# A change to a kernel

A Trainium2 kernel in raw Bass. Each change is traced through the code before it is run; then its result is given, and at the end why.

## The inputs

The reference program's inputs, by name, type and shape:

~~~text
x: float32 [6250, 32]
src: int32 [100000]
dst: int32 [100000]
edge_attr3_2x32: float32 [100000, 2, 32]
edge_attr_2: float32 [100000, 2]
edge_attr_3: float32 [100000, 3]
L0_gnn_W1a: float32 [32, 64]
L0_gnn_b1a: float32 [64]
L0_gnn_W2a: float32 [64, 64]
L0_gnn_b2a: float32 [64]
L0_gnn_W1b: float32 [64, 64]
L0_gnn_b1b: float32 [64]
L0_gnn_W2b: float32 [64, 32]
L0_gnn_b2b: float32 [32]
L1_gnn_W1: float32 [32, 32]
L1_gnn_b1: float32 [32]
L1_gnn_W2s: float32 [32, 64]
L1_gnn_b2s: float32 [64]
L1_gnn_W2d: float32 [32, 64]
L1_gnn_b2d: float32 [64]
L1_gnn_attn: float32 [1, 2, 32]
L2_gnn_weight: float32 [4, 4, 32, 32]
L3_gnn_stn1_w: float32 [125, 1, 64]
L3_gnn_stn1_b: float32 [64]
L3_gnn_stn2_w: float32 [125, 64, 64]
L3_gnn_stn2_b: float32 [64]
L3_gnn_stn3_w: float32 [64, 64]
L3_gnn_stn3_b: float32 [64]
L3_gnn_stn4_w: float32 [64, 3]
L3_gnn_stn4_b: float32 [3]
L3_gnn_conv_w: float32 [125, 32, 32]
L3_gnn_conv_b: float32 [32]
~~~

## The kernel

This version passes the check below. Parts that the changes do not touch are left out, as marked.

~~~python
from contextlib import ExitStack, contextmanager
import concourse.bass as bass
import concourse.mybir as mybir
import numpy as np
F32 = mybir.dt.float32
BF16 = mybir.dt.bfloat16
I32 = mybir.dt.int32
ALU = mybir.AluOpType
ACT = mybir.ActivationFunctionType
AX = mybir.AxisListType
N, E = 6250, 100000
D_IN, D_HID, HEADS = 32, 64, 2
K3 = 125
P = 128
# ... lines 15 to 17 left out
LO = 128
NB = -(-N // LO)
KEYS = NB + 1
NN = NB * LO
LAST = N - (NB - 1) * LO
T = 8
G = 104
QUADS = G // 4
# ... lines 26 to 29 left out
SLO, DLO, UV, UVW, SRC, DST, DPOS, HEAD = 0, 1, 2, 4, 7, 8, 9, 10
S_W = HEAD + D_HID
D_W = S_W + 3 * D_IN // 2
NODE = DLO
# ... lines 34 to 39 left out
    def sem(self, name):
        s = self.nc.alloc_semaphore(name=f"{name}_{self.nc.next_id()}")
        self.made.append(s)
        return s
    def sems(self, *names):
        return [self.sem(n) for n in names]
@contextmanager
def phase(nc):
    ph = Phase(nc)
    with ExitStack() as ctx:
        ph.ctx = ctx
# ... lines 51 to 55 left out
        self.eng, self.sem, self.n = eng, sem, 0
    def after(self, ins):
        ins.then_inc(self.sem, 1)
        self.n += 1
        self.eng.wait_ge(self.sem, self.n)
# ... lines 61 to 66 left out
    def again(self):
        self.eng.sem_clear(self.sem)
        self.n = 0
# ... lines 70 to 72 left out
        self.of = [ph.sems(f"{name}{b}a", f"{name}{b}b") for b in range(buffers)]
        self.seen = ph.sem("paced")
# ... lines 75 to 81 left out
    def wait(self, eng, b, groups):
        eng.wait_ge(self.of[b][0], groups * (16 * self.HALF))
        eng.sem_inc(self.seen, 1)
        eng.wait_ge(self.of[b][1], groups * (16 * self.HALF))
# ... lines 86 to 88 left out
        self.of = sb(k, ph, "spare", [LO, T, self.WIDTH])
        self.cleared, self.seen = ph.sems("cleared", "spared")
    def begin(self, pool):
        pool.sem_inc(self.cleared, T // 2)
    def again(self, pool, g, t):
        if t % (T // 2) == 0:
            pool.sem_inc(self.seen, 1)
            pool.wait_ge(self.cleared, g * (T // 2) + (t + T // 2) // 2)
            pool.sem_inc(self.seen, 1)
# ... lines 98 to 100 left out
def sb(k, ph, name, shape, dt=F32):
    ctx = ph.ctx if ph is not None else k.ctx
    return ctx.enter_context(k.nc.sbuf_tensor(f"{name}_{k.nc.next_id()}", shape, dt))
def pb(k, ph, name, shape, dt=F32):
    return ph.ctx.enter_context(k.nc.psum_tensor(f"{name}_{k.nc.next_id()}", shape, dt))
def dram(k, name, shape, dt=F32):
    return k.nc.dram_tensor(f"{name}_{k.nc.next_id()}", shape, dt).ap()
# ... lines 108 to 127 left out
def across(ap, n=128):
    return ap.unsqueeze(0).broadcast_to([n, ap.shape[0]])
def window(ap, offset, dims):
    return bass.AP(ap.tensor, ap.offset + offset, [list(ap.ap[0]), *[list(d) for d in dims]])
def last(ap, n):
    return ap.unsqueeze(len(ap.shape)).broadcast_to([*ap.shape, n])
def tiles(g):
    return bass.ds(g * T, T)
def load_blocks(k, eng, table, g):
    eng.reg_load(k.registers[eng.engine], table[0:1, bass.ds(g * T + LEAD, T)])
def block_of(k, eng, t):
    return eng.snap(k.registers[eng.engine][t], min_val=0, max_val=NB - 1)
def blocks_of(k, eng):
    return [block_of(k, eng, t) for t in range(T)]
def at_block(ap, v):
    return ap[:, bass.ds(v, 1), :].rearrange("p a f -> p (a f)")
# ... lines 144 to 148 left out
    def __init__(self, k, ph, rows=None):
        self.k = k
        self.rows = sb(k, ph, "rows", [LO, T, LO], BF16) if rows is None else rows
        self.of = pb(k, ph, "column16", [LO, LO, T], BF16)
# ... lines 153 to 164 left out
def one_hot(dve, out, column16, lo):
    return dve.tensor_tensor(out, column16, mid(lo, LO), ALU.is_equal)
def constants_phase(k, weights, x):
    nc = k.nc
    k.column = sb(k, None, "column", [LO, LO])
    k.column_less = sb(k, None, "column_less", [LO, 8])
    k.lane = sb(k, None, "lane", [LO, 1])
    k.eighth = sb(k, None, "eighth", [LO, 1])
    k.ident = sb(k, None, "ident", [LO, LO])
    k.ident16 = sb(k, None, "ident16", [LO, LO], BF16)
# ... lines 175 to 183 left out
        made, own, cleared, loaded = ph.sems("made", "own", "cleared", "loaded")
        with nc.Block() as block:
            @block.gpsimd
            def _(pool):
                nc.gpsimd.iota(col_i[:], pattern=[[1, LO]], base=0, channel_multiplier=0).then_inc(made, 1)
                nc.gpsimd.iota(lane_i[:], pattern=[[1, 1]], base=0, channel_multiplier=1).then_inc(made, 1)
                nc.gpsimd.iota(diff_i[:], pattern=[[1, LO]], base=0, channel_multiplier=-1).then_inc(made, 1)
# ... lines 191 to 225 left out
        self.of = stn2_w, conv_w, tent_w
# ... lines 227 to 234 left out
        stn2_w, conv_w, tent_w = self.of
# ... lines 236 to 251 left out
        now = bass.ds(i * self.step, self.step)
# ... lines 253 to 273 left out
    def one_hots(self, k, dve, g, b, column=None):
        column = k.column[:, 0:KEYS] if column is None else column
        at = self.key[:, bass.ds(g * T, T), :].rearrange("p t a -> p (t a)")
# ... lines 277 to 280 left out
def fill_rows(eng, rows, tile, sem, n, count=1):
    parts = rows.rearrange("(n p t) f -> n p (t f)", p=LO, t=FILL)[bass.ds(n, count)].rearrange("n p f -> p n f")
    of = tile[:].rearrange("p t f -> p (t f)")
# ... lines 284 to 293 left out
        loaded, own, drawn, filled, hot, counted, cleared, weighed = ph.sems(
            "loaded", "own", "drawn", "filled", "hot", "counted", "cleared", "weighed")
# ... lines 296 to 298 left out
            def _(sp):
                sp.wait_ge(cleared, 1)
                for n, of in enumerate((src, dst)):
                    edge_loads(sp, raw[n], of, 1, loaded)
                for to, of, width in ((uv_s, uv, 2), (uvw_s, uvw, 3)):
                    edge_loads(sp, to[:].rearrange("p t f -> p (t f)"), of.rearrange("e f -> (e f)"), width, loaded)
                sp.wait_ge(loaded, 128)
                k.table_w.load(sp, weighed)
                sp.wait_ge(weighed, 16 * TableWeights.LOADS)
            @block.scalar
            def _(act):
                act.wait_ge(drawn, 1)
                for n in range(FILLS):
                    fill_rows(act, s_rows, empty, filled, n)
                act.wait_ge(loaded, 128)
                nc.scalar.copy(s.head[:, :, UV:UVW], uv_s[:])
                nc.scalar.copy(s.head[:, :, UVW:SRC], uvw_s[:])
                act.wait_ge(filled, 16 * FILLS)
# ... lines 317 to 356 left out
    rows = G
# ... lines 358 to 364 left out
        numbered, own, ready, stored, loaded, cleared = ph.sems(
            "numbered", "own", "ready", "stored", "loaded", "cleared")
        with nc.Block() as block:
            @block.gpsimd
            def _(pool):
                nc.gpsimd.iota(tile_i[:], pattern=[[1, T]], base=0, channel_multiplier=T).then_inc(numbered, 1)
# ... lines 371 to 397 left out
            def _(sp):
                sp.wait_ge(ready, 1)
                for n in range(2):
                    sp.dma_start(lists[n].rearrange("(p t) -> p t", t=T), found_i[:, n, :]).then_inc(stored, 16)
                sp.wait_ge(stored, 32)
                sp.wait_ge(cleared, 2)
                for n, to in enumerate((k.of_src, k.of_dst)):
                    sp.dma_start(to[:, LEAD:LEAD + G * T], lists[n].unsqueeze(0)).then_inc(loaded, 16)
                sp.wait_ge(loaded, 32)
# ... lines 407 to 419 left out
        hot, ranked, own, placed, headed, seen, fetched, drawn, filled, split, stored = ph.sems(
            "hot", "ranked", "own", "placed", "headed", "seen", "fetched", "drawn", "filled", "split", "stored")
# ... lines 422 to 542 left out
    def __init__(self, k, ph, count=T, room=None):
# ... lines 544 to 546 left out
        part = lambda first, width: room[:, first * count:(first + width) * count]
# ... lines 548 to 552 left out
    def cell(self, dve, c, at):
        frac, rest = self.side[:, :, 1, :], self.side[:, :, 0, :]
        c.after(dve.tensor_scalar(frac, at, 4.0, None, ALU.mult))
        floor_clipped(dve, c, frac, self.whole[:], (self.q_i[:], self.q[:], self.over[:]), 3)
        c.after(dve.tensor_tensor(frac, frac, self.whole[:], ALU.subtract))
        c.after(dve.tensor_scalar(rest, frac, -1.0, 1.0, ALU.mult, ALU.add))
    def index(self, dve, c, node, index):
        whole, flat = self.whole, self.flat[:]
        c.after(dve.tensor_scalar(self.upper[:], whole[:, :, 2], 1.5, 73.0, ALU.is_gt, ALU.mult))
        c.after(dve.tensor_tensor(self.upper[:], self.upper[:], whole[:, :, 2], ALU.add))
        for scale, of, more in ((10.0, node, whole[:, :, 0]), (5.0, flat, whole[:, :, 1]), (3.0, flat, self.upper[:])):
            c.after(dve.scalar_tensor_tensor(flat, of, scale, more, ALU.mult, ALU.add))
        c.after(dve.tensor_copy(index, flat))
    def corners(self, dve, c, weights):
        side, count = self.side, self.count
        c.after(dve.tensor_tensor(self.pair[:], last(side[:, :, :, 1], 2),
                                  side[:, :, :, 2].unsqueeze(2).broadcast_to([LO, count, 2, 2]), ALU.mult))
        c.after(dve.tensor_tensor(weights.rearrange("p t (a b) -> p t a b", a=2), last(side[:, :, :, 0], 4),
                                  self.pair[:].rearrange("p t b d -> p t (b d)").unsqueeze(2).broadcast_to([LO, count, 2, 4]), ALU.mult))
# ... lines 572 to 576 left out
        self.pos, self.cell, self.q, self.over = (sb(k, ph, n, [LO, count, 2]) for n in ("pos", "cell", "q", "over"))
        self.q_i = sb(k, ph, "q_i", [LO, count, 2], I32)
        self.tent = sb(k, ph, "tent", [LO, count, 2, 2])
        self.flat = sb(k, ph, "flat", [LO, count])
    def cells(self, dve, c, uv, node, index):
        q, over, cell, flat = self.q[:], self.over[:], self.cell[:], self.flat[:]
# ... lines 583 to 595 left out
    def corners(self, dve, c, weights):
        c.after(dve.tensor_tensor(weights.rearrange("p t (a b) -> p t a b", a=2), last(self.tent[:, :, :, 0], 2),
                                  self.tent[:, :, :, 1].unsqueeze(2).broadcast_to([LO, self.count, 2, 2]), ALU.mult))
def zeros(k):
    return mid(k.zero16[:], 4)
def clear_sums(k, acc_p, banks):
    for n in range(banks):
        m = k.nc.tensor.matmul(acc_p[:, n, :], k.zero16[:], zeros(k), start=True, stop=False)
    return m
# ... lines 605 to 611 left out
        row = [sb(k, ph, "row", [LO, T, D_W]) for _ in range(4)]
        hot16 = [sb(k, ph, "hot16", [LO, LO, T], BF16) for _ in range(2)]
        hot_s = [sb(k, ph, "hot_s", [LO, T, LO]) for _ in range(2)]
        turned_s = sb(k, ph, "turned_s", [LO, T, LO], BF16)
# ... lines 616 to 621 left out
        turned_p = pb(k, ph, "turned_p", [LO, T, LO], BF16)
        feat_p = pb(k, ph, "feat_p", [LO, T, LO])
        sum_p = [pb(k, ph, f"sum_p{b}", [LO, 2, 512]) for b in range(2)]
        hot, based, own, turned, copied, widened, picked, joined, summed, ready, seen = ph.sems(
            "hot", "based", "own", "turned", "copied", "widened", "picked", "joined", "summed", "ready", "seen")
        loaded = [ph.sem(f"loaded{b}") for b in range(4)]
# ... lines 628 to 633 left out
            def _(sp):
                with sp.Fori(0, QUADS) as i:
                    for b in range(4):
                        g = i * 4 + b
                        scattered.wait(sp, b, i)
                        sp.sem_inc(ready, 1)
                        sp.wait_ge(based, i * 4 + b)
                        sp.sem_inc(ready, 1)
                        sp.dma_start(row[b][:, :, 0:S_W], group(s_rows, g)).then_inc(loaded[b], 16)
# ... lines 643 to 742 left out
        row = [sb(k, ph, "row", [LO, T, D_W]) for _ in range(4)]
        hot_d = [sb(k, ph, "hot_d", [LO, LO, T], BF16) for _ in range(2)]
        acc_p = pb(k, ph, "acc_p", [LO, 7, 512])
        acc = acc_p[:].rearrange("p a (h f) -> p (a h) f", f=2 * D_IN)
        lo_now = [sb(k, ph, "lo_now", [LO, T], BF16) for _ in range(2)]
        column16 = columns(k, ph)
        hot, kept, summed, ready, seen, own = ph.sems("hot", "kept", "summed", "ready", "seen", "own")
        loaded = [ph.sem(f"loaded{b}") for b in range(4)]
        with nc.Block() as block:
            @block.sync
            def _(sp):
                with sp.Fori(0, QUADS) as i:
                    for b in range(4):
                        sp.wait_ge(summed, i * 4 + (b + 1))
                        sp.sem_inc(ready, 1)
                        sp.wait_ge(kept, i * 8 + (2 * b + 2))
                        sp.sem_inc(ready, 1)
                        sp.dma_start(row[b][:], group(d_rows, i * 4 + b)).then_inc(loaded[b], 16)
# ... lines 761 to 775 left out
            def _(act):
                act.sem_inc(kept, 8)
                with act.Fori(0, QUADS) as i:
                    for b in range(4):
                        act.wait_ge(loaded[b], i * 16 + 16)
                        act.sem_inc(seen, 1)
                        to = tiles(i * 4 + b)
                        nc.scalar.copy(k.lo_d[:, to], row[b][:, :, DLO]).then_inc(kept, 1)
                        nc.scalar.copy(k.src_d[:, to], row[b][:].bitcast(I32)[:, :, SRC]).then_inc(kept, 1)
# ... lines 785 to 807 left out
        self.bias = sb(k, ph, "bias", [onwards * self.C, 1] if across_nodes else [LO, self.C]) if self.biases else None
# ... lines 809 to 819 left out
        for of in self.biases:
# ... lines 821 to 828 left out
def dense_phase(k, src, K, layers, finish, behind=None, shelf=None):
    nc = k.nc
    S = len(layers) - 1
# ... lines 832 to 852 left out
        turned, back, taken, own, cleared, weighed, ready = ph.sems("turned", "back", "taken", "own", "cleared", "weighed", "ready")
        shelved, stored, storing = ph.sems("shelved", "stored", "storing")
        copied = [ph.sem(f"copied{s}") for s in range(S + 1)]
        made = [ph.sem(f"made{s}") for s in range(S)]
        lowered = [ph.sem(f"lowered{s}") for s in range(S)]
        exped = [ph.sem(f"exped{s}") for s in range(S)]
# ... lines 859 to 997 left out
        to = dest[:, first:first + count, :]
# ... lines 999 to 1003 left out
        now, over = slice(first, first + count), rest[:, 0:count, :]
        part = lambda n: to[:, now, n * C:(n + 1) * C]
# ... lines 1006 to 1013 left out
        to = dest[:, first:first + count, :]
# ... lines 1015 to 1019 left out
        to = dest[:, first:first + count, :]
# ... lines 1021 to 1026 left out
        own = ph.sem("own")
        with nc.Block() as block:
            @block.vector
            def _(dve):
                body(dve, Chain(dve, own), ph)
# ... lines 1032 to 1040 left out
        own, ready, rooted = ph.sems("own", "ready", "rooted")
# ... lines 1042 to 1056 left out
            def _(act):
                act.wait_ge(ready, 1)
                nc.scalar.activation(root[:], var[:], ACT.Sqrt).then_inc(rooted, 1)
def elu_phase(k, v, C, bias=None, degree=None):
# ... lines 1061 to 1063 left out
        own, ready, exped = ph.sems("own", "ready", "exped")
        with nc.Block() as block:
            @block.vector
            def _(dve):
                c = Chain(dve, own)
                mean_and_bias(dve, c, v, C, bias, degree, d)
                dve.tensor_scalar(low[:], v[:], 0.0, None, ALU.min).then_inc(ready, 1)
                dve.wait_ge(exped, 1)
                c.after(dve.tensor_scalar(v[:], v[:], 0.0, -1.0, ALU.max, ALU.add))
                dve.tensor_tensor(v[:], v[:], low[:], ALU.add)
            @block.scalar
            def _(act):
                act.wait_ge(ready, 1)
                nc.scalar.activation(low[:], low[:], ACT.Exp).then_inc(exped, 1)
# ... lines 1078 to 1086 left out
    def __init__(self, k, ph, src, K, weights, C, rows, side, wide, piece, table, tail=None, shared=False, banks=5, zs=2):
        self.k, self.src, self.K, self.C, self.rows, self.side = k, src, K, C, rows, side
        self.wide, self.step, self.tail, self.piece = wide, wide - 1, tail, piece
        self.cells = (side - 1) // self.step
# ... lines 1091 to 1105 left out
        self.now = [sb(k, ph, "now", [LO, 3, self.copies, K], BF16) for _ in range(2)]
        self.rest = [sb(k, ph, "rest", [LO, K]) for _ in range(2)]
        self.turned = [sb(k, ph, "turned", [LO, len(self.stacks), LO], BF16) for _ in range(2)]
        self.z = [sb(k, ph, "z", [LO, min(rows, piece * most) * self.cells * self.unit]) for _ in range(zs)]
        self.turned_p = pb(k, ph, "turned_p", [LO, 8, LO], BF16)
        self.made_p = [pb(k, ph, f"made_p{n}", [LO, 512]) for n in range(self.banks)]
        self.taken, self.seen, self.flipped, self.copied, self.made, self.weighed = ph.sems(
            "taken", "seen", "flipped", "copied", "made", "weighed")
        self.ready, self.waited, self.asked = ph.sems("ready", "waited", "asked")
# ... lines 1115 to 1119 left out
        for to, of in zip(self.weights, self.weights_of):
# ... lines 1121 to 1127 left out
        cells, unit = self.cells, self.unit
        to = self.flat[:, bass.ds(g, 1), :].rearrange("p a (c r u) -> p (a c) r u", c=cells, r=self.rows)
# ... lines 1130 to 1219 left out
            def _(sp):
                table.sync(sp)
                table.finish(sp)
# ... lines 1223 to 1242 left out
            def _(act):
                table.begin_copies(act)
                with act.Fori(0, NB // 2) as i:
                    for b in range(2):
                        table.scalar(act, i * 2 + b, b, i)
                table.scalar(act, NB - 1, 0, NB // 2, more=False)
# ... lines 1249 to 1258 left out
class PairTable:
    PAIRS, PARTS = NB // 2, 25
    STEPS = 2 * PARTS
    BANKS, ZS, PIECE = 4, 4, 5
# ... lines 1263 to 1363 left out
class Convolution:
    WIDE, SPAN, CELLS = 3, 20, 2
# ... lines 1366 to 1373 left out
class Indices:
# ... lines 1375 to 1381 left out
    def put_part(self, dve, of, part, b):
        dve.sem_inc(self.seen, 1)
        dve.tensor_copy(self.now[b][:], of[:, part * T:part * T + T]).then_inc(self.ready, 1)
# ... lines 1385 to 1402 left out
def second_sum_phase(k, table, dest, making):
    nc = k.nc
    with phase(nc) as ph:
        column16 = columns(k, ph)
        got = [sb(k, ph, "got", [LO, T, 3 * D_HID], BF16) for _ in range(4)]
        hot_d = [sb(k, ph, "hot_d", [LO, LO, T], BF16) for _ in range(2)]
        sum_p = [pb(k, ph, f"sum_p{b}", [LO, T, D_HID]) for b in range(2)]
        hot, summed, own, seen = ph.sems("hot", "summed", "own", "seen")
        gathered = Landings(ph, "gathered", 4)
        indices = Indices(k, ph, k.src_d)
        other = PairTable(k, ph, *making)
        spare = Spare(k, ph)
        with nc.Block() as block:
            @block.gpsimd
            def _(pool):
                spare.begin(pool)
                with pool.Fori(0, QUADS) as i:
                    for b in range(4):
                        pool.wait_ge(indices.ready, i * 4 + (b + 1))
                        pool.sem_inc(seen, 1)
                        gather(pool, got, table, indices, i, b, gathered, spare=spare)
            @block.vector
            def _(dve):
# ... lines 1426 to 1430 left out
                def group_of(i, b):
                    g, b2 = i * 4 + b, b % 2
                    one_hot(dve, hot_d[b2][:], column16[:], k.lo_d[:, tiles(g)]).then_inc(hot, 1)
                    load_blocks(k, dve, k.of_dst, g - 1)
                    now = blocks_of(k, dve)
                    dve.wait_ge(summed, g + 1)
# ... lines 1437 to 1451 left out
                dve.wait_ge(summed, G + 1)
# ... lines 1453 to 1456 left out
            def sums(pe, i, b):
                g, b2 = i * 4 + b, b % 2
                pe.wait_ge(hot, g + 1)
                gathered.wait(pe, b, i + 1)
# ... lines 1461 to 1464 left out
                m.then_inc(summed, 1)
            @block.sync
            def _(sp):
                other.sync(sp)
            @block.tensor
            def _(pe):
                nc.tensor.matmul(sum_p[1][:].rearrange("p t f -> p (t f)"), k.zero16[:], zeros(k),
                                 start=True, stop=True).then_inc(summed, 1)
# ... lines 1473 to 1475 left out
                with pe.Fori(0, other.PAIRS) as i:
                    for b in range(4):
# ... lines 1478 to 1480 left out
                        sums(pe, i, b)
                other.multiply(pe, other.PAIRS, range(other.PARTS), 1)
                for i in range(other.PAIRS, QUADS):
                    for b in range(4):
                        sums(pe, i, b)
            @block.scalar
            def _(act):
                other.scalar(act)
# ... lines 1489 to 1509 stand in the diff
        held_p = pb(k, ph, "held_p", [LO, 512])
# ... lines 1511 to 1521 stand in the diff
                with pool.Fori(0, QUADS) as i:
# ... lines 1523 to 1528 stand in the diff
                c = Chain(dve, own)
                column.begin(dve)
                cells(dve, c, 0)
# ... lines 1532 to 1599 stand in the diff
        self.C = C
    def corner(self, g, a, b, d, n):
        C, span = self.C, Convolution.SPAN
        return window(g[:], (a * 15 + b * 3 + d) * C, [(span * C, T), (C, n), (1, C)])
    PART = T // 2
    def some(self, g, part, at, dims):
        span = Convolution.SPAN
        return window(g[:], (part * self.PART * span + at) * self.C, dims)
    def part(self, dve, c, at, weights, msg, part):
        C, tile = self.C, (Convolution.SPAN * self.C, self.PART)
        now = slice(part * self.PART, (part + 1) * self.PART)
        for n in range(4):
            v = self.some(at, part, n // 2 * 15 + n % 2 * 3, [tile, (C, 2), (1, C)])
            m = dve.tensor_tensor(v, v, last(weights[:, now, 2 * n:2 * n + 2], C), ALU.mult)
        c.after(m)
        for a in range(2):
            to = self.some(at, part, a * 15, [tile, (3 * C, 2), (1, C)])
            m = dve.tensor_tensor(to, to, self.some(at, part, a * 15 + 1, [tile, (3 * C, 2), (1, C)]), ALU.add)
# ... lines 1618 to 1627 left out
def spline_phase(k, conv, dest):
    nc = k.nc
    C = conv.C
    with phase(nc) as ph:
        got = [sb(k, ph, "got", [LO, T, conv.SPAN * C]) for _ in range(4)]
        msg = [sb(k, ph, "msg", [LO, T, C]) for _ in range(4)]
        hot_s = [sb(k, ph, "hot_s", [LO, T, LO]) for _ in range(4)]
        hot16 = [sb(k, ph, "hot16", [LO, LO, T], BF16) for _ in range(4)]
        acc_p = pb(k, ph, "acc_p", [LO, 4, 512])
        acc = acc_p[:].rearrange("p a (h f) -> p (a h) f", f=C)
# ... lines 1638 to 1640 left out
        column = PsumColumns(k, ph, prod[:].bitcast(BF16)[:, :, 0:2, :].rearrange("p t c f -> p t (c f)"))
        hot, based, weighed, widened, summed, own, seen = ph.sems("hot", "based", "weighed", "widened", "summed", "own", "seen")
        gathered = Landings(ph, "gathered", 4)
        indices = Indices(k, ph, k.spline_i, 4)
        corners = Corners(C)
        spare = Spare(k, ph)
        with nc.Block() as block:
            @block.gpsimd
            def _(pool):
                spare.begin(pool)
                with pool.Fori(0, QUADS) as i:
                    for b in range(4):
                        pool.wait_ge(indices.ready, i * 4 + (b + 1))
                        pool.sem_inc(seen, 1)
                        if b == 0:
                            pool.wait_ge(summed, i * 4 + 2)
# ... lines 1657 to 1659 left out
            def _(dve):
# ... lines 1661 to 1664 left out
                dve.sem_inc(based, 2)
                with dve.Fori(0, QUADS) as i:
                    c.again()
                    for b in range(4):
                        g, b2 = i * 4 + b, b % 2
                        gathered.wait(dve, b, i + 1)
# ... lines 1671 to 1680 left out
            def _(act):
                with act.Fori(0, QUADS) as i:
                    for b in range(4):
                        g = i * 4 + b
                        act.wait_ge(based, g + 1)
                        nc.scalar.copy(weight[b % 2], k.spline_w[:, tiles(g), :]).then_inc(weighed, 1)
                        act.wait_ge(hot, g + 1)
                        nc.scalar.copy(hot_s[b][:], hot16[b][:].rearrange("p l t -> p t l")).then_inc(widened, 1)
            @block.tensor
            def _(pe):
                column.turn(pe)
                clear_sums(k, acc_p, 4).then_inc(summed, 6)
                with pe.Fori(0, QUADS) as i:
                    for b in range(4):
                        g = i * 4 + b
                        load_blocks(k, pe, k.of_src, g)
                        now = blocks_of(k, pe)
# ... lines 1698 to 1716 left out
def score_phase(k, table, feat, d_rows, a):
    nc = k.nc
    H = T * HEADS
    with phase(nc) as ph:
# ... lines 1721 to 1758 left out
        with nc.Block() as block:
            @block.sync
            def _(sp):
                with sp.Fori(0, QUADS) as i:
                    for b in range(4):
                        sp.wait_ge(stored[b], i * 32)
                        sp.sem_inc(fetched, 1)
                        sp.dma_start(prod[b][:], group(d_rows, i * 4 + b)[:, :, HEAD:S_W]).then_inc(loaded[b], 16)
            @block.gpsimd
            def _(pool):
                nc.gpsimd.iota(row_i[:], pattern=[[1, 1]], base=0, channel_multiplier=1).then_inc(prepared, 1)
                spare.begin(pool)
                with pool.Fori(0, QUADS) as i:
                    for b in range(4):
                        pool.wait_ge(indices.ready, i * 4 + (b + 1))
                        pool.sem_inc(seen, 1)
                        gather(pool, got, table, indices, i, b, gathered, spare=spare)
# ... lines 1776 to 1850 left out
            def base(pe, g):
                load_blocks(k, pe, k.of_dst, g)
                now = blocks_of(k, pe)
# ... lines 1854 to 1878 left out
            def _(pe):
# ... lines 1880 to 1882 left out
                nc.tensor.matmul(top_p[:], k.zero16[:], zeros(k), start=True, stop=True).then_inc(summed, 1)
                pe.sem_inc(started, 1)
                pe.wait_ge(summed, 1)
# ... lines 1886 to 1890 left out
                with pe.Fori(0, G // 8) as i:
                    for b in range(8):
# ... lines 1893 to 1895 left out
                        nc.tensor.transpose(e_p[:, 0:LO], e16[:].rearrange("p s h -> p (s h)"), k.ident16[:]).then_inc(e_turned, 1)
# ... lines 1897 to 1910 left out
            def copies(act, b, g, count):
                act.wait_ge(turned, g + 1)
                act.wait_ge(stored[b], count)
                act.sem_inc(seen, 1)
                nc.scalar.copy(turned16[b][:], turned_p[:]).then_inc(copied, 1)
                nc.scalar.copy(turned_s[:], turned_p[:]).then_inc(copied, 1)
            def exps_of(act, g, b):
                act.wait_ge(lessened, g + 1)
                nc.scalar.activation(a.exps[:, tiles(g), :], z[:], ACT.Exp)
                nc.scalar.activation(top_exp[b % 2][:, 1], z[:], ACT.Exp).then_inc(exped, 1)
            def keep_maxima(act, g, b):
                act.wait_ge(maxed, g + 1)
                act.sem_inc(seen, 1)
                nc.scalar.copy(a.tops[:, tiles(g), :], top_exp[b % 2][:, 0]).then_inc(kept, 1)
            @block.scalar
            def _(act):
                act.sem_inc(kept, 1)
                for g in range(2):
                    act.wait_ge(turned, g + 1)
                    nc.scalar.copy(turned16[g][:], turned_p[:]).then_inc(copied, 1)
                    nc.scalar.copy(turned_s[:], turned_p[:]).then_inc(copied, 1)
                with act.Fori(0, QUADS) as i:
                    for b in range(4):
                        g = i * 4 + b
                        act.wait_ge(e_turned, g + 1)
                        nc.scalar.copy(e_t[:], e_p[:, 0:LO]).then_inc(e_copied, 1)
# ... lines 1937 to 1942 left out
                        act.dma_start(group(a.turned, g), turned16[b][:]).then_inc(stored[b], 16)
# ... lines 1944 to 1946 left out
                for b in range(4):
                    act.wait_ge(stored[b], QUADS * 32)
def factors_phase(k, lists, a):
    nc = k.nc
    M = G * T
    with phase(nc) as ph:
        block_i, block_f = sb(k, ph, "block_i", [LO, M], I32), sb(k, ph, "block_f", [LO, M + 2])
# ... lines 1954 to 1960 stand in the diff
            return window(x, (M - 1) * HEADS + h if backwards else h, [(-HEADS if backwards else HEADS, M)])
        with nc.Block() as block:
            @block.sync
            def _(sp):
                sp.dma_start(block_i[:], across(lists[1])).then_inc(loaded, 16)
            @block.vector
            def _(dve):
                c = Chain(dve, own)
                tops, sums = groups_late(a.tops, "tops"), groups_late(a.sums, "sums")
                dve.memset(block_f[:, 0:1], -1.0)
                dve.memset(block_f[:, M + 1:], -1.0)
                dve.wait_ge(loaded, 16)
# ... lines 1973 to 1982 left out
                c.after(dve.tensor_tensor(less[:], tops, less[:], ALU.subtract))
                dve.sem_inc(ready, 1)
                dve.wait_ge(exped, 1)
                c.after(dve.tensor_tensor(part[:], less[:], sums, ALU.mult))
# ... lines 1987 to 1992 left out
                c.after(dve.tensor_tensor(down[:], down[:], part[:], ALU.subtract))
                c.after(dve.tensor_tensor(part[:], up[:], down[:], ALU.add))
                c.after(dve.tensor_scalar(part[:], part[:], 1e-9, None, ALU.max))
                c.after(dve.reciprocal(part[:], part[:]))
                c.after(dve.tensor_tensor(part[:], part[:], less[:], ALU.mult))
# ... lines 1998 to 2005 stand in the diff
    with phase(nc) as ph:
        prod = [sb(k, ph, "prod", [LO, T, D_HID]) for _ in range(4)]
        turned16 = [sb(k, ph, "turned16", [LO, T, LO], BF16) for _ in range(2)]
        hot_d = [sb(k, ph, "hot_d", [LO, T, LO]) for _ in range(2)]
# ... lines 2010 to 2013 left out
        factor_p = [pb(k, ph, f"factor_p{b}", [LO, 512]) for b in range(2)]
        acc_p = pb(k, ph, "acc_p", [LO, 4, 512])
        acc = acc_p[:].rearrange("p a (h f) -> p (a h) f", f=D_IN)
        picked, weighed, exped, based_d, summed_d, hot_made, own, fetched, seen = ph.sems(
            "picked", "weighed", "exped", "based_d", "summed_d", "hot_made", "own", "fetched", "seen")
        loaded = [ph.sem(f"loaded{b}") for b in range(4)]
        turned = [ph.sem(f"turned{b}") for b in range(2)]
        per_head = lambda x: x[:].rearrange("p t (h f) -> p (t h) f", h=HEADS)
        got = [sb(k, ph, "got", [LO, T, conv.SPAN * C]) for _ in range(2)]
        hot_s = [sb(k, ph, "hot_s", [LO, T, LO]) for _ in range(2)]
# ... lines 2024 to 2026 left out
        hot, based_s, summed_s, asked, stepped = ph.sems("hot", "based_s", "summed_s", "asked", "stepped")
        asked_p, fetched_a = ph.sems("asked_p", "fetched_a")
        gathered = Landings(ph, "gathered", 2)
        indices = Indices(k, ph, None, 2)
        spline, corners = Spline(k, ph, 4 * T, k.src_d[:].bitcast(F32)), Corners(C)
        weight, index = sb(k, ph, "weight", [LO, 4 * T, 8]), sb(k, ph, "index", [LO, 4 * T], I32)
        def cells(dve, c, i):
            head = k.head_s[:, bass.ds(i * (4 * T), 4 * T), :]
            spline.cell(dve, c, head[:, :, UVW:SRC])
            spline.index(dve, c, head[:, :, NODE], index[:])
        with nc.Block() as block:
            @block.sync
            def _(sp):
                with sp.Fori(0, QUADS) as i:
                    for b in range(4):
                        g, b2 = i * 4 + b, b % 2
                        sp.wait_ge(picked, g + 1)
                        sp.sem_inc(fetched, 1)
                        sp.dma_start(turned16[b2][:], group(a.turned, g)).then_inc(turned[b2], 16)
                        sp.wait_ge(based_d, g + 1)
                        sp.sem_inc(fetched, 1)
                        sp.dma_start(prod[b][:], group(a.prods, g)).then_inc(loaded[b], 16)
            @block.gpsimd
            def _(pool):
                with pool.Fori(0, G // 2) as i:
                    for b in range(2):
                        def half(n):
                            pool.wait_ge(indices.ready, i * 4 + (2 * b + n + 1))
                            pool.sem_inc(asked, 1)
                        gather(pool, got, conv.table, indices, i, b, gathered, half)
            @block.tensor
            def _(pe):
                clear_sums(k, acc_p, 4).then_inc(summed_d, 1)
                pe.sem_inc(picked, 2)
                nc.tensor.matmul(sum_p[1][:].rearrange("p t f -> p (t f)"), k.zero16[:], zeros(k),
                                 start=True, stop=True).then_inc(summed_s, 1)
                def sums(g, b2):
                    load_blocks(k, pe, k.of_dst, g)
                    now = blocks_of(k, pe)
# ... lines 2066 to 2091 left out
            def _(dve):
                c = Chain(dve, own)
                def sums_and_softmax(g, b):
                    ex, b2 = prod[b % 4], b % 2
                    load_blocks(k, dve, k.of_src, g)
                    now = blocks_of(k, dve)
# ... lines 2098 to 2111 left out
                    made = c.step(dve.tensor_tensor(per_head(ex), per_head(ex), last(total[:], D_IN), ALU.mult))
# ... lines 2113 to 2156 left out
            def _(act):
# ... lines 2158 to 2175 left out
                with act.Fori(0, QUADS) as i:
                    steps.again()
                    for b in range(4):
# ... lines 2179 to 2183 left out
                        at = per_head(prod[b])
                        for n in range(H):
                            m = nc.scalar.activation(at[:, n, :], at[:, n, :], ACT.Exp, bias=below[b2][:, n:n + 1],
                                                     scale=alpha[b2][:, n:n + 1])
# ... lines 2188 to 2198 left out
def gin_layers(k, s_rows, d_rows, making):
    nc, w, n, xs = k.nc, k.w, k.dense_w, k.xs
    with layer(k):
        b = sb(k, None, "b", [LO, NB, D_HID])
        with layer(k):
# ... lines 2204 to 2206 left out
            with layer(k):
                h16 = sb(k, None, "h16", [LO, NB, LO], BF16)
                sums = sb(k, None, "sums", [LO, NB, K3 + 1])
# ... lines 2210 to 2255 left out
def last_layers(k, conv, t32):
    w, xs = k.w, k.xs
    with layer(k):
        y = sb(k, None, "y", [LO, NB, D_IN])
        with layer(k):
# ... lines 2261 to 2264 left out
            t16 = sb(k, None, "t16", [LO, NB, D_IN], BF16)
# ... lines 2266 to 2276 left out
def program(nc, x, src, dst, edge_attr3_2x32, edge_attr_2, edge_attr_3, W1a, b1a, W2a, b2a, W1b, b1b, W2b, b2b,
# ... lines 2278 to 2282 left out
    with ExitStack() as ctx:
        k.ctx = ctx
        weights = {
            "attn": across(attn.rearrange("a h f -> (a h f)")), "stn1_b": across(stn1_b), "stn2_b": across(stn2_b),
            "conv_b": across(conv_b),
# ... lines 2288 to 2295 left out
        k.table_w = TableWeights(k, stn2_w, conv_w, tent_w)
        k.of_src, k.of_dst = (sb(k, None, n, [1, LEAD + G * T + T], I32) for n in ("of_src", "of_dst"))
        lists = [dram(k, "blocks", [G * T], I32) for _ in range(2)]
        s_rows, d_rows = dram(k, "s_rows", [SLOTS, S_W]), dram(k, "d_rows", [SLOTS, D_W])
        with layer(k):
            s = Sorter(k)
            load_phase(k, s, src, dst, edge_attr_2, edge_attr_3, s_rows)
            starts_phase(k, s, lists)
            place_phase(k, s, edge_attr3_2x32.rearrange("e h f -> (e h f)"), s_rows, d_rows)
# ... lines 2305 to 2310 stand in the diff
        def clear(dve, c, ph):
            dve.memset(k.head_s[:, G * T:, :], 0.0)
            dve.memset(k.lo_d[:, G * T:], -1.0)
            dve.memset(k.lo_s[:, G * T:], -1.0)
            dve.memset(k.src_d[:, G * T:], 0)
# ... lines 2316 to 2325 left out
        k.spline_w = sb(k, None, "spline_w", [LO, G * T, 8])
        k.spline_i = sb(k, None, "spline_i", [LO, (G + AHEAD + 1) * T], I32)
# ... lines 2328 to 2335 left out
                def _(sp):
                    full = (NB - 1) * LO
                    sp.dma_start(out[0:full].rearrange("(j p) f -> p j f", p=LO), k.xs[:, 0:NB - 1, :]).then_inc(stored, 16)
                    sp.dma_start(out[full:N], k.xs[0:LAST, NB - 1, :]).then_inc(stored, 16)
                    sp.wait_ge(stored, 32)
# ... lines 2341 to 2360 left out
~~~

## The check

Each version is built for the chip and then run in the instruction-level simulator with its race detector on. The run must end, and the outputs must be finite and agree with the reference within bounds. A version can fail by a data race, a semaphore race, a deadlock, NaN or inf, wrong values, a read of memory that it has not written, or a refusal by the build. The simulator fills memory that was never written with NaN and refuses most reads of bytes that still belong to an earlier tile.

## Change 1, to the kernel above

~~~diff
--- before.py
+++ after.py
@@ -1489,21 +1489,23 @@
 def tent_phase(k, table, t16, dest):
     nc = k.nc
     W = 2 * D_IN + 4
+    EARLY, RING, NINE = 6, 8, 9
     with phase(nc) as ph:
         got = [sb(k, ph, "got", [LO, T, 2 * W]) for _ in range(4)]
-        msg = [sb(k, ph, "msg", [LO, T, D_IN]) for _ in range(2)]
-        hot16 = [sb(k, ph, "hot16", [LO, LO, T], BF16) for _ in range(2)]
-        hot_s = [sb(k, ph, "hot_s", [LO, T, LO]) for _ in range(2)]
-        turned_s = sb(k, ph, "turned_s", [LO, T, LO], BF16)
+        msg = [sb(k, ph, "msg", [LO, T, D_IN]) for _ in range(4)]
+        hot16 = [sb(k, ph, "hot16", [LO, LO, T], BF16) for _ in range(4)]
+        hot_s = [sb(k, ph, "hot_s", [LO, T, LO]) for _ in range(4)]
+        row = [sb(k, ph, "row", [LO, LO * T], BF16) for _ in range(4)]
+        crossed_s = [sb(k, ph, "crossed_s", [LO, LO, T], BF16) for _ in range(RING)]
         here, there = sb(k, ph, "here", [LO, T, 3]), sb(k, ph, "there", [LO, T, 3])
         uvw = sb(k, ph, "uvw", [LO, T, 3])
         spline = Spline(k, ph)
-        turned_p = pb(k, ph, "turned_p", [LO, T, LO], BF16)
-        here_p = pb(k, ph, "here_p", [LO, T, 64])
+        here_p = pb(k, ph, "here_p", [LO, RING, LO])
         acc_p = pb(k, ph, "acc_p", [LO, 4, 512])
         acc = acc_p[:].rearrange("p a (h f) -> p (a h) f", f=D_IN)
-        hot, based, turned, copied, widened, picked, summed, own, seen = ph.sems(
-            "hot", "based", "turned", "copied", "widened", "picked", "summed", "own", "seen")
+        hot, based, crossed, widened, picked, taken, summed, own, stepped, seen = ph.sems(
+            "hot", "based", "crossed", "widened", "picked", "taken", "summed", "own", "stepped", "seen")
+        loaded = [ph.sem(f"loaded{b}") for b in range(4)]
         gathered = Landings(ph, "gathered", 4)
         indices = Indices(k, ph, None)
         tent = Tent(k, ph, 4 * T)
@@ -1511,11 +1513,21 @@
         tent_w = held_p[:, 0:16 * T].rearrange("p (t x) -> p t x", x=4)
         column = PsumColumns(k, ph)
         tent_i = sb(k, ph, "tent_i", [LO, 4 * T], I32)
+        rows = k.lo_rows.rearrange("(g x) -> g x", g=G)
+        LAPS = G // RING - 1
         def cells(dve, c, i):
             head = k.head_s[:, bass.ds(i * (4 * T), 4 * T), :]
             tent.cells(dve, c, head[:, :, UV:UVW], head[:, :, NODE], tent_i[:])
         spare = Spare(k, ph)
         with nc.Block() as block:
+            @block.sync
+            def _(sp):
+                with sp.Fori(0, QUADS) as i:
+                    for b in range(4):
+                        g = i * 4 + b
+                        sp.wait_ge(crossed, g + 1)
+                        sp.sem_inc(seen, 1)
+                        sp.dma_start(row[b][:], across(rows[bass.ds(g, 1)].rearrange("a x -> (a x)"))).then_inc(loaded[b], 16)
             @block.gpsimd
             def _(pool):
                 spare.begin(pool)
@@ -1523,6 +1535,9 @@
                     for b in range(4):
                         pool.wait_ge(indices.ready, i * 4 + (b + 1))
                         pool.sem_inc(seen, 1)
+                        if b == 0:
+                            pool.wait_ge(summed, i * 4 + 2)
+                            pool.sem_inc(seen, 1)
                         gather(pool, got, table, indices, i, b, gathered, spare=spare)
             @block.vector
             def _(dve):
@@ -1532,68 +1547,105 @@
                 tent.corners(dve, c, tent_w)
                 for b in range(3):
                     indices.put_part(dve, tent_i, b, b)
-                with dve.Fori(0, QUADS) as i:
+                dve.sem_inc(taken, RING)
+                def group_of(g, quad, b8):
+                    b = b8 % 4
+                    indices.put_part(dve, tent_i, (b + 3) % 4, (b + 3) % 4)
+                    if b == 0:
+                        cells(dve, c, quad + 1)
+                    dve.wait_ge(summed, g + 3)
+                    one_hot(dve, hot16[b][:], column.of[:], k.lo_s[:, tiles(g)]).then_inc(hot, 1)
+                    gathered.wait(dve, b, quad + 1)
+                    v = got[b][:].rearrange("p t (c f) -> p t c f", c=2)
+                    dve.tensor_copy(there[:], v[:, :, 0, 2 * D_IN:2 * D_IN + 3])
+                    for n in range(2):
+                        part = v[:, :, n, 0:2 * D_IN].rearrange("p t (d f) -> p t d f", d=2)
+                        m = dve.tensor_tensor(part, part, last(tent_w[:, b * T:b * T + T, 2 * n:2 * n + 2], D_IN), ALU.mult)
+                    c.after(m)
+                    c.after(dve.tensor_tensor(v[:, :, 0, 0:2 * D_IN], v[:, :, 0, 0:2 * D_IN], v[:, :, 1, 0:2 * D_IN], ALU.add))
+                    dve.tensor_tensor(msg[b][:], v[:, :, 0, 0:D_IN], v[:, :, 0, D_IN:2 * D_IN], ALU.add).then_inc(based, 1)
+                    if b == 3:
+                        tent.corners(dve, c, tent_w)
+                    dve.wait_ge(picked, g + (RING + 1))
+                    c.after(dve.tensor_tensor(uvw[:], k.head_s[:, tiles(g), UVW:SRC], there[:], ALU.add))
+                    of = here_p[:, b8, 0:T * NINE].rearrange("p (t s f) -> p t f s", t=T, s=3)
+                    c.after(dve.tensor_reduce(here[:], of, AX.X, ALU.add))
+                    dve.sem_inc(taken, 1)
+                    c.after(dve.tensor_tensor(uvw[:], uvw[:], here[:], ALU.subtract))
+                    c.after(dve.tensor_scalar(uvw[:], uvw[:], 0.0, 1.0, ALU.max, ALU.min))
+                    spline.cell(dve, c, uvw[:])
+                    spline.index(dve, c, k.head_s[:, tiles(g), NODE], k.spline_i[:, tiles(g)])
+                    spline.corners(dve, c, k.spline_w[:, tiles(g), :])
+                with dve.Fori(0, LAPS) as i:
                     c.again()
-                    for b in range(4):
-                        g, b2 = i * 4 + b, b % 2
-                        indices.put_part(dve, tent_i, (b + 3) % 4, (b + 3) % 4)
-                        if b == 0:
-                            cells(dve, c, i + 1)
-                        dve.wait_ge(summed, g)
-                        one_hot(dve, hot16[b2][:], column.of[:], k.lo_s[:, tiles(g)]).then_inc(hot, 1)
-                        gathered.wait(dve, b, i + 1)
-                        v = got[b][:].rearrange("p t (c f) -> p t c f", c=2)
-                        dve.tensor_copy(there[:], v[:, :, 0, 2 * D_IN:2 * D_IN + 3])
-                        for n in range(2):
-                            part = v[:, :, n, 0:2 * D_IN].rearrange("p t (d f) -> p t d f", d=2)
-                            m = dve.tensor_tensor(part, part, last(tent_w[:, b * T:b * T + T, 2 * n:2 * n + 2], D_IN), ALU.mult)
-                        c.after(m)
-                        c.after(dve.tensor_tensor(v[:, :, 0, 0:2 * D_IN], v[:, :, 0, 0:2 * D_IN], v[:, :, 1, 0:2 * D_IN], ALU.add))
-                        dve.tensor_tensor(msg[b2][:], v[:, :, 0, 0:D_IN], v[:, :, 0, D_IN:2 * D_IN], ALU.add).then_inc(based, 1)
-                        if b == 3:
-                            tent.corners(dve, c, tent_w)
-                        dve.wait_ge(picked, g + 1)
-                        c.after(dve.tensor_tensor(uvw[:], k.head_s[:, tiles(g), UVW:SRC], there[:], ALU.add))
-                        c.after(dve.tensor_reduce(here[:], here_p[:, :, 0:9].rearrange("p t (s f) -> p t f s", s=3), AX.X, ALU.add))
-                        c.after(dve.tensor_tensor(uvw[:], uvw[:], here[:], ALU.subtract))
-                        c.after(dve.tensor_scalar(uvw[:], uvw[:], 0.0, 1.0, ALU.max, ALU.min))
-                        spline.cell(dve, c, uvw[:])
-                        spline.index(dve, c, k.head_s[:, tiles(g), NODE], k.spline_i[:, tiles(g)])
-                        spline.corners(dve, c, k.spline_w[:, tiles(g), :])
-                dve.wait_ge(summed, G + 2)
+                    for b in range(RING):
+                        group_of(i * RING + b, i * 2 + b // 4, b)
+                for b in range(RING):
+                    group_of(LAPS * RING + b, LAPS * 2 + b // 4, b)
+                dve.wait_ge(summed, G + 7)
                 dve.tensor_copy(dest[:], acc[:, 0:NB, :])
             @block.scalar
             def _(act):
-                with act.Fori(0, G // 2) as i:
-                    for b in range(2):
-                        act.wait_ge(turned, i * 2 + (b + 1))
-                        nc.scalar.copy(turned_s[:], turned_p[:]).then_inc(copied, 1)
-                        nc.scalar.copy(hot_s[b][:], hot16[b][:].rearrange("p l t -> p t l")).then_inc(widened, 1)
+                def cross(g, lap, b8):
+                    to, b = crossed_s[b8][:].rearrange("p l t -> p (l t)"), b8 % 4
+                    act.wait_ge(loaded[b], lap * 16 + 16)
+                    act.sem_inc(seen, 1)
+                    act.wait_ge(picked, g + 1)
+                    act.sem_inc(seen, 1)
+                    m = nc.scalar.activation(to, row[b][:], ACT.Abs, bias=k.lane[:], scale=-1.0)
+                    steps.after(m)
+                    nc.scalar.activation(to, to, ACT.Relu, bias=1.0, scale=-1.0).then_inc(crossed, 1)
+                def group_of(g, b8):
+                    act.wait_ge(hot, g + 1)
+                    nc.scalar.copy(hot_s[b8 % 4][:], hot16[b8 % 4][:].rearrange("p l t -> p t l")).then_inc(widened, 1)
+                steps = Chain(act, stepped)
+                act.sem_inc(crossed, 4)
+                for g in range(EARLY):
+                    cross(g, g // 4, g)
+                with act.Fori(0, LAPS) as i:
+                    steps.again()
+                    for b in range(RING):
+                        group_of(i * RING + b, b)
+                        cross(i * RING + (b + EARLY), i * 2 + (b + EARLY) // 4, (b + EARLY) % RING)
+                for b in range(RING):
+                    g = LAPS * RING + b
+                    group_of(g, b)
+                    if g + EARLY < G:
+                        cross(g + EARLY, (g + EARLY) // 4, (b + EARLY) % RING)
             @block.tensor
             def _(pe):
+                def pick(g, b8):
+                    load_blocks(k, pe, k.of_src, g)
+                    now = blocks_of(k, pe)
+                    pe.wait_ge(crossed, g + 5)
+                    pe.wait_ge(taken, g + 1)
+                    for t in range(T):
+                        m = nc.tensor.matmul(here_p[:, b8, t * NINE:(t + 1) * NINE], crossed_s[b8][:, :, t],
+                                             t16[:, bass.ds(now[t], 1), 0:NINE].rearrange("p a f -> p (a f)"), start=True, stop=True)
+                    m.then_inc(picked, 1)
+                def sums(g, b):
+                    load_blocks(k, pe, k.of_src, g)
+                    now = blocks_of(k, pe)
+                    pe.wait_ge(widened, g + 1)
+                    pe.wait_ge(based, g + 1)
+                    for t in range(T):
+                        m = nc.tensor.matmul(at_block(acc, now[t]), hot_s[b][:, t, :], msg[b][:, t, :],
+                                             start=False, stop=False)
+                    m.then_inc(summed, 1)
                 column.turn(pe)
-                clear_sums(k, acc_p, 4).then_inc(summed, 1)
-                with pe.Fori(0, QUADS) as i:
-                    for b in range(4):
-                        g, b2 = i * 4 + b, b % 2
-                        pe.wait_ge(hot, g + 1)
-                        pe.wait_ge(copied, g)
-                        for t in range(T):
-                            m = nc.tensor.transpose(turned_p[:, t, :], hot16[b2][:, :, t], k.ident16[:])
-                        m.then_inc(turned, 1)
-                        load_blocks(k, pe, k.of_src, g)
-                        now = blocks_of(k, pe)
-                        pe.wait_ge(copied, g + 1)
-                        for t in range(T):
-                            m = nc.tensor.matmul(here_p[:, t, 0:D_IN], turned_s[:, t, :], at_block(t16, now[t]),
-                                                 start=True, stop=True)
-                        m.then_inc(picked, 1)
-                        pe.wait_ge(widened, g + 1)
-                        pe.wait_ge(based, g + 1)
-                        for t in range(T):
-                            m = nc.tensor.matmul(at_block(acc, now[t]), hot_s[b2][:, t, :], msg[b2][:, t, :],
-                                                 start=False, stop=False)
-                        m.then_inc(summed, 1)
+                clear_sums(k, acc_p, 4).then_inc(summed, 6)
+                pe.sem_inc(picked, RING)
+                for g in range(EARLY):
+                    pick(g, g)
+                with pe.Fori(0, LAPS) as i:
+                    for b in range(RING):
+                        pick(i * RING + (b + EARLY), (b + EARLY) % RING)
+                        sums(i * RING + b, b % 4)
+                for b in range(RING):
+                    g = LAPS * RING + b
+                    if g + EARLY < G:
+                        pick(g + EARLY, (b + EARLY) % RING)
+                    sums(g, b % 4)
                 close_sums(k, acc_p, 4).then_inc(summed, 1)
 class Corners:
     def __init__(self, C):
@@ -1954,7 +2006,7 @@
         same, apart = sb(k, ph, "same", [LO, M + 1]), sb(k, ph, "apart", [LO, M + 1])
         up, down, less, part = (sb(k, ph, n, [LO, M, HEADS]) for n in ("up", "down", "less", "part"))
         splits = Splits(k, ph, [LO, M, HEADS])
-        loaded, own, ready, exped = ph.sems("loaded", "own", "ready", "exped")
+        loaded, own, ready, exped, filed = ph.sems("loaded", "own", "ready", "exped", "filed")
         def back(x):
             return window(x, M - 1, [(-1, M)])
         def head(x, h, backwards=False):
@@ -1998,8 +2050,11 @@
                 splits.put(dve, c, part[:], lambda n: a.factor16[:, 0:M, n, :])
             @block.scalar
             def _(act):
+                act.dma_start(k.lo_rows.rearrange("(g p t) -> p g t", p=LO, t=T),
+                              k.lo_s[:, 0:G * T].rearrange("p (g t) -> p g t", t=T)).then_inc(filed, 16)
                 act.wait_ge(ready, 1)
                 nc.scalar.activation(less[:], less[:], ACT.Exp).then_inc(exped, 1)
+                act.wait_ge(filed, 16)
 def message_phase(k, a, dest, conv, shift):
     nc = k.nc
     H, C = T * HEADS, conv.C
@@ -2305,6 +2360,7 @@
         k.head_s = sb(k, None, "head_s", [LO, (G + 4) * T, 7])
         k.lo_d = sb(k, None, "lo_d", [LO, (G + 2) * T], BF16)
         k.lo_s = sb(k, None, "lo_s", [LO, (G + 2) * T], BF16)
+        k.lo_rows = dram(k, "lo_rows", [G * LO * T], BF16)
         k.src_d = sb(k, None, "src_d", [LO, (G + AHEAD) * T], I32)
         k.degree = sb(k, None, "degree", [LO, NB])
         t32 = sb(k, None, "t32", [LO, NB, 4])
~~~

### Trace

1. The hunks.
- `tent_phase` allocations: `msg`, `hot16`, `hot_s` go to 4 buffers. New are `row` (4), `crossed_s` (8), `here_p` [128, 8, 128] fp32 and the semaphores `crossed`, `taken`, `stepped`, `loaded[4]`. `turned_s`, `turned_p`, `turned`, `copied` are removed.
- A new `sp` block broadcasts `rows[g]` into `row[b]`; `LAPS` = 104 // 8 − 1 = 12.
- `pool` gains `wait_ge(summed, i*4+2)` at b == 0.
- `dve`, `act` and `pe` are rewritten as 12 laps of 8 groups plus a tail; `cross` and `pick` run 6 groups ahead.
- `factors_phase` stores `k.lo_s` to `k.lo_rows` under `filed`.
- `program` declares `lo_rows`, 104·128·8 bf16.

2. PSUM space. `here_p` holds 8·128·4 = 4096 B, two banks. `acc_p` takes 4, `held_p` 1, and `column16` (128·8·2 = 2048 B) 1. The total is 8 of 8. The old version had 1 + 1 + 4 + 1 + 1 = 8. It fits exactly. SBUF grows by about 8 + 16 + 4 + 8 + 2 − 2 = 36 KiB; the total cannot be formed from the printed lines.

3. Banks of `here_p`. Each slot is 128·4 = 512 B, so slots 0–3 share one bank and slots 4–7 share the other. All slots span 128 partitions. `pick` writes `here_p[:, b8, t*9:(t+1)*9]`, 72 columns of 128, inside its slot. `dve` reads `here_p[:, b8, 0:72]` in `tensor_reduce`. The Trainium skill, "PSUM — Partial Sum Buffer", states that two engines on one bank and quadrant collide even on disjoint columns, so the guard has to be by bank.

4. Counts on `taken` and `picked`. `taken` starts at 8, and the reduce of group h raises it to h + 9. `pick(g)` does `pe.wait_ge(taken, g + 1)`, so it follows the reduce of g − 8, its own slot. `picked` starts at 8 and `pick(g)` raises it to g + 9, which is what `dve.wait_ge(picked, g + (RING + 1))` asks. By address both directions close.

5. Is the bank guarded in the prologue? `pick(0)` to `pick(5)` need `taken` ≥ 1…6, already met by the initial 8, and `crossed` ≥ g + 5. Neither depends on a reduce. The reduce of group 0 reads slot 0 after `picked` ≥ 9, which is `pick(0)` alone. No earlier wait of `dve` in group 0 brings in a later pick:
- `summed` ≥ 3 comes from `clear_sums`, issued before the picks.
- `gathered.wait` depends on `pool`, which waits on `indices.ready` and `summed` ≥ 2.
So `pick(1)`, `pick(2)` and `pick(3)` write slots 1–3 of the first bank with no semaphore chain to the read of slot 0. Only timing separates them.

6. Steady state. The `pe` order is `pick(h+6)`, `sums(h)`. `sums(h−1)` waits on `based` ≥ h, which `dve` raises in group h − 1 after the reduce of h − 2. So `pick(h+6)` is unordered with the reduces of h − 1 and later ones, up to a limit. The reduce of group r follows `summed` ≥ r + 3, that is `sums(r−4)`, hence `pick(r+2)`. The reduce of r is therefore unordered with `pick(r+3)` to `pick(r+7)`; `pick(r+8)` waits on `taken`.
- r = 0: slots 3, 4, 5, 6, 7; slot 3 shares the bank of slot 0.
- r = 1: slots 4, 5, 6, 7, 0; slot 0 shares the bank. `pick(8)` needs `taken` ≥ 9, `crossed` ≥ 13 and `sums(1)`; `sums(1)` needs `based` ≥ 2, raised in group 1 just before the reduce of 1. The write of slot 0 is thus released at about the moment `dve` reads slot 1.
- r = 50 (slot 2): `pick(56)` and `pick(57)` write slots 0 and 1, the same bank. `pick(57)` follows `sums(50)`, released by `based` of group 50.
- r = 103: no picks remain, so it is clean.
For most groups `pick(r+7)` writes slot r − 1 of the bank being read. With waits by slot, two banks cannot separate a ring with this lead. The bank conflict is unguarded.

7. Accumulation bits. Each pick matmul has `start=True, stop=True` and accumulates nothing. Clearing the bits leaves the data of other slots in place, and `acc_p` lies in other banks. No wrong value arises here.

8. `row` and `crossed`. `crossed` starts at 4 and `cross(g)` raises it to g + 5. `sp` waits for g + 1, so load g follows `cross(g−4)`, the last reader of `row[b]`. `loaded[b]` ≥ lap·16 + 16: g = 6 has lap 1 and value 32 on b = 2; g = 103 has lap 25 and value 416 = 26·16. `cross(g)` waits on `picked` ≥ g + 1, so `pick(g−8)` has finished reading `crossed_s[b8]`. `steps.after(m)` orders Abs before Relu. The bodies of these buffers are closed by those waits.

9. `summed`. It starts at 6 and `sums(g)` gives g + 7. `dve` waits for g + 3, which is `sums(g−4)`, the reader of `msg[b]` and `hot_s[b]`, itself after the `act` read of `hot16[b]`. The end value is 6 + 104 + 1 = 111 = G + 7. `pool` waits for i·4 + 2: at i = 2 that is `sums(3)`, which needs gathers of quad 0 only. No cycle follows. Progress check: `cross(h+6)` needs `pick(h−2)`, and `pick(h+6)` needs the reduce of h − 2, both earlier.

10. Bulk increments. `dve.sem_inc(taken, 8)`, `pe.sem_inc(picked, 8)` and `act.sem_inc(crossed, 4)` each come before that engine's own later increments. Waits such as `taken` ≥ 1 fall inside the first jump, met by that one increment. `pe.sem_inc(picked, RING)` is a sequencer step and may fire before `clear_sums` ends; `cross` touches no PSUM. `steps.again()` follows the wait in `after`, and only `act` uses `stepped`. The tail of `dve` continues the chain count without a clear: the traced body ends at the count each lap reaches, which holds. Whether the detector objects to a run-ahead increment on `taken` without a `seen` step is something the Trainium skill does not say.

11. Values. `lo_rows` is laid out (g, p, t), so `row[q, p·8 + t]` = `lo_s[p, t]`. Relu(1 − |lane − lo|) is 1 where lo equals the partition, exact in bf16 for integers up to 128. `crossed_s[:, :, t]` is [node, edge], as `turned_s[:, t, :]` was. Nine columns are what the old reduce used. The store has 16-byte runs, 128·104/16 = 832 descriptors per engine, below the limit of 65,535, and `act.wait_ge(filed, 16)` ends it. The order of `factors_phase` against `tent_phase`, and the writer of `k.lo_s`, are in lines left out. The operands are legal: fp32 bias pointer `k.lane`, one PSUM input to the reduce, no cast in either DMA.

12. Weighing. Counts, space and values close. The one fault on the printed lines is the TensorE write and VectorE read of one bank of `here_p`, guarded by slot only. It is unordered from group 0 and recurs on nearly every group. A detector that compared bytes alone would miss it, and a semaphore complaint at step 10 is a lesser possibility. The forecast is a data race on the PSUM bank.

Verdict before the run: it fails with a data race (chance of passing: 27 in 100).

### Result

The version failed with a data race.

~~~text
PsumBankConflict: PSUM bank conflict (core 0): DVE READ(here_p_14190) and the earlier PE WRITE(here_p_14190) both use PSUM bank 0, partitions 0-31, and nothing orders them: the earlier instruction is PE instruction #20402 and engine DVE is only synchronized with PE instructions through #20378.
Prior Instruction I-16452 :  PE Matmult out=[dt.float32@here_p_14190_set+447:[[1024, 128], [1, 9]]] in=[dt.bfloat16@t16_14114_set:R[PE_tmp_16450][[1568, 128], [1, 9]], dt.bfloat16@crossed_s_14181_set+7:[[1024, 128], [8, 128]]] start_tensor_calc=True stop_tensor_calc=True tile_size=(128, 128) tile_position=(0, 0)  update:S[picked_14196]++1
Current Instruction I-14656 : DVE TensorReduce wait:S[own_14199]>=21 out=[dt.float32@here_14186_set:[[24, 128], [1, 24]]] in=[dt.float32@here_p_14190_set:[[1024, 128], [9, 8], [1, 3], [3, 3]]] op=AluOpType.add axis=AxisListType.X  update:S[own_14199]++1
~~~

## Trying a fix

Step 5 found this. The DVE READ starts at `here_p` offset 0, slot 0. The PE WRITE at 447 = 3·128 + 7·9 is tile 7 of slot 3, so `pick(3)`. PE #20402 minus #20378 is 24, three picks of eight matmuls. Both waits must cover four-slot banks.

~~~diff
--- before.py
+++ after.py
@@ -1567,5 +1567,5 @@
                     if b == 3:
                         tent.corners(dve, c, tent_w)
-                    dve.wait_ge(picked, g + (RING + 1))
+                    dve.wait_ge(picked, g + (RING + 4 - b8 % 4))
                     c.after(dve.tensor_tensor(uvw[:], k.head_s[:, tiles(g), UVW:SRC], there[:], ALU.add))
                     of = here_p[:, b8, 0:T * NINE].rearrange("p (t s f) -> p t f s", t=T, s=3)
@@ -1619,5 +1619,5 @@
                     now = blocks_of(k, pe)
                     pe.wait_ge(crossed, g + 5)
-                    pe.wait_ge(taken, g + 1)
+                    pe.wait_ge(taken, g + (4 - b8 % 4))
                     for t in range(T):
                         m = nc.tensor.matmul(here_p[:, b8, t * NINE:(t + 1) * NINE], crossed_s[b8][:, :, t],
~~~

Each reduce now follows all four picks of its bank, and refilling that bank follows its four reduces: `pick(8)` needs `taken` 12, the reduce of 3. No cycle appears: `pick(h+6)` needs at most reduce h + 1, which needs only `sums(h-3)` and picks already issued. The last wait is `picked` 112, `pick(103)`. A fault hidden in left-out helpers or other buffers remains the main risk. Chance of passing: 83 in 100.

The patched version passed the check.

The run confirms, in the simulator only since the patched version was not run on a chip, that waiting by bank cures the fault. Both waits changed together, so neither is proven alone. `pick(h+6)` now needs up to the reduce of h + 1, where `taken` asked for that of h − 2 and `crossed` brought in that of h − 1, so some overlap is given up. The forecast's "needs only `sums(h-3)` and picks already issued" is false: group h + 1 also waits for its gather through `gathered.wait`.

## Why change 1 failed

The rule comes from the Trainium skill, "PSUM — Partial Sum Buffer": two engines on one bank and quadrant collide even on disjoint columns. Before the change, `dve.wait_ge(picked, g + 1)` covered every pick issued, and the picks of g + 1 followed `pe.wait_ge(hot, g + 1)` of that group, raised after the reduce of g.

On a chip, overlapping accesses raise `PSUM_COLLISION` and can return wrong reads (not run).

The trace in hindsight. Step 5 decided it. Step 6 errs twice.

"unordered with `pick(r+3)` to `pick(r+7)`": `pick(r+7)` needs `cross(r+7)`, issued after `act.wait_ge(hot, g + 1)` at the value r + 2, raised after the reduce of r. The range ends at `pick(r+6)`. `pick(8)` follows the reduce of 1 and `pick(57)` that of 50. For the same reason `pick(h+6)` follows the reduce of h − 1, which step 6 calls unordered. In the steady state the reduces of slots 1 and 5 meet no unordered pick of their bank, so six slots of eight conflict, not the "nearly every group" of step 12.

"r = 0: slots 3, 4, 5, 6, 7": `clear_sums` meets `summed` for r ≤ 3, so picks 1–6 are unordered; for r = 1, picks 2–7.

Step 10's doubt named no fault: the patched version keeps the bulk increments and an unpaced `taken`, which settles the simulator only. Step 11 rested on left-out lines for phase order and the writer of `k.lo_s`.

To carry over. When a change packs a ring of slots into one PSUM tensor and lets TensorE run ahead, map each slot to its 2 KiB bank and check that the semaphores order every write against every other engine's access to that bank and quadrant, starting with the prologue, where pre-loaded counts satisfy the waits.
